# A change to a kernel

A Trainium2 kernel in raw Bass. Each change is traced through the code before it is run; then its result is given, and at the end why.

## The inputs

From the reference program:

~~~python
kernel_name = 'mk_seq_postln_d1_jaxref_r4_2083a7'
~~~

The reference program's inputs, by name, type and shape:

~~~text
L0_attn_x: float32 [8, 1024, 256]
L0_attn_ln_g: float32 [256]
L0_attn_ln_b: float32 [256]
L0_attn_w_qkv: float32 [768, 256]
L0_attn_b_qkv: float32 [768]
L0_attn_w_ent: float32 [1, 256]
L0_attn_b_ent: float32 [1]
L0_attn_w_out: float32 [256, 256]
L0_attn_b_out: float32 [256]
L0_ffn_w_gate: float32 [704, 256]
L0_ffn_w_up: float32 [704, 256]
L0_ffn_w_down: float32 [256, 704]
~~~

## The kernel

This version passes the check below. Parts that the changes do not touch are left out, as marked.

~~~python
from contextlib import ExitStack
import concourse.bass as bass
from concourse import mybir
F32 = mybir.dt.float32
BF16 = mybir.dt.bfloat16
I32 = mybir.dt.int32
ALU = mybir.AluOpType
ACT = mybir.ActivationFunctionType
X = mybir.AxisListType.X
P = 128
B, S, H = 8, 1024, 256
NH, HD = 16, 16
I = 704
BLOCK = 16
TOK = B * S
QUAD = 512
TT = QUAD // P
NQ = TOK // QUAD
KH = H // P
GH = 4
NG = NH // GH
KT = S // P
NB = I // BLOCK
IT = (I + P - 1) // P
IREST = I - (IT - 1) * P
HALF = I // 2
EXP_SCALE = HD ** -0.5 / 0.1
OUT_SCALE = 0.1
MASKED = -1e30
RMAGIC = 0x5F3759DF
C_ROUND = float(2 ** 22 + 4)
MIDS = ((5.0, 1), (3.5, 2), (2.5, 1), (1.75, 2), (1.25, 1), (0.75, 1), (0.25, 1))
Q_PARTS = (0, 0, 1, 1, 0, 2)
K_PARTS = (0, 1, 0, 1, 2, 0)
ROWS = HD * len(Q_PARTS)
MROWS = 3
RING = 4
def steps_of_group():
    out = []
    for qc in range(2):
        for kt in range(TT * (qc + 1)):
            first = max(QUAD * qc, P * kt)
            out.append((qc, kt, first, QUAD * (qc + 1) - first))
    return out
def chunks_of_head():
    out = []
    for qt in range(KT):
        n = P * (qt + 1)
        for k0 in range(0, n, QUAD):
            out.append((qt, k0, min(QUAD, n - k0)))
# ... lines 51 to 57 stand in the diff
    qk_d = nc.dram_tensor("qk_parts", [B * NG, 2, 3, GH * HD, S], BF16, kind="Internal").ap()
    v_d = nc.dram_tensor("v_padded", [B * NG, P, KT, GH * 32], F32, kind="Internal").ap()
    ctx = ExitStack()
    with ctx:
        def sb(name, shape, dt=F32, c=ctx):
            return c.enter_context(nc.sbuf_tensor(name, shape, dt))
        def sem(name, c=ctx):
            return c.enter_context(nc.semaphore(name))
        ident = sb("ident", [P, P])
        identb = sb("identb", [P, P], BF16)
        future = sb("future", [P, P], BF16)
        attn = sb("attn", [P, TOK // P, H])
        wgT = sb("wgT", [P, KH, I])
        wuT = sb("wuT", [P, KH, I])
        wdT = sb("wdT", [P, IT, H])
        phases = (constants, project, attention, weights, feed_forward)
        env = dict(locals())
        constants(nc, env)
        project(nc, env)
        attention(nc, env)
        weights(nc, env)
        feed_forward(nc, env)
def wait_apart(eng, sem, value, fence):
    eng.wait_ge(sem, value)
    if not isinstance(value, int):
        eng.sem_inc(fence, 1)
def before_last(n):
    return 0 if isinstance(n, int) and n == 0 else n - 1
class Chain:
    def __init__(self, eng, sem, base=0):
        self.eng, self.sem, self.base, self.n = eng, sem, base, 0
    def link(self, ins, fence=None):
        self.n += 1
        ins.then_inc(self.sem, 1)
        if fence:
            wait_apart(self.eng, self.sem, self.base + self.n, fence)
        else:
            self.eng.wait_ge(self.sem, self.base + self.n)
def inverse_root(dve, chain, var, eps, work, r):
    v, a, bits = work
    chain.link(dve.tensor_scalar(v, var, eps, None, ALU.add))
    chain.link(dve.tensor_single_scalar(bits, v.bitcast(I32), 1, ALU.logical_shift_right))
    chain.link(dve.tensor_scalar(r.bitcast(I32), bits, -1.0, float(RMAGIC), ALU.mult, ALU.add))
    for _ in range(3):
        chain.link(dve.tensor_tensor(a, r, r, ALU.mult))
        chain.link(dve.scalar_tensor_tensor(out=a, in0=a, scalar=-0.5, in1=v, op0=ALU.mult, op1=ALU.mult))
        chain.link(dve.scalar_tensor_tensor(out=r, in0=a, scalar=1.5, in1=r, op0=ALU.add, op1=ALU.mult))
ROOT_LINKS = 3 + 3 * 3
def constants(nc, env):
    ident, identb, future = env["ident"], env["identb"], env["future"]
    with nc.semaphore("const_step") as const_step, nc.Block() as block:
        @block.gpsimd
        def _(pool):
            ch = Chain(pool, const_step)
            ch.link(pool.memset(ident[:], 0.0))
            ch.link(pool.memset(future[:], 0.0))
            ch.link(pool.affine_select(out=ident[:], in_=ident[:], compare_op=ALU.not_equal, fill=1.0, base=0,
                                       pattern=[[-1, P]], channel_multiplier=1))
            ch.link(pool.affine_select(out=future[:], in_=future[:], compare_op=ALU.is_ge, fill=MASKED, base=0,
                                       pattern=[[-1, P]], channel_multiplier=1))
            ch.link(pool.tensor_copy(identb[:], ident[:]))
def project(nc, env):
    x_q, qk_d, v_d = env["x_q"], env["qk_d"], env["v_d"]
    ident = env["ident"]
    FT = 2 * NH * HD // P
    with ExitStack() as c:
        def sb(name, shape, dt=F32):
            return c.enter_context(nc.sbuf_tensor(name, shape, dt))
        def sem(name):
            return c.enter_context(nc.semaphore(name))
        def pair(name):
            return [sem(f"{name}_{u}") for u in range(2)]
# ... lines 130 to 138 left out
        mv = sb("mv", [P, TT, 2])
# ... lines 140 to 148 left out
        ps = [c.enter_context(nc.psum_tensor(f"ps{k}", [P, QUAD], F32)) for k in range(8)]
        T_BANK, QK_BANK, V_BANK = 0, 2, 6
# ... lines 151 to 154 left out
        step = sem("step")
# ... lines 156 to 173 left out
        with nc.Block() as block:
            @block.sync
            def _(sp):
                for dst, src in ((wqk[:], env["w_qkT"].rearrange("(k p) n -> p k n", p=P)),
# ... lines 178 to 181 left out
                    sp.dma_start(dst, src).then_inc(w_in, 16)
                def load(n, i, u):
                    sp.wait_ge(xn_ready, TT * n - TT)
                    sp.dma_start(xin[:, u], x_q[bass.ds(n, 1)].rearrange("o p t h -> (o p) t h")).then_inc(x_in[u], 16)
                for u in range(2):
                    sp.dma_start(xin[:, u], x_q[u]).then_inc(x_in[u], 16)
                def stores(i):
                    for u in range(2):
                        n = 2 * i + u
                        for ft in range(FT):
                            sp.wait_ge(part3, FT * n + ft + 1)
# ... lines 193 to 198 left out
                        sp.wait_ge(v_gated, TT * (n + 1))
# ... lines 200 to 204 left out
                with sp.Fori(0, NQ // 2 - 1) as i:
                    for u in range(2):
                        sp.wait_ge(xn_ready, TT * (2 * i + u + 1))
# ... lines 208 to 211 left out
                for u in range(2):
                    sp.wait_ge(qk_out[u], 16 * QK_DMAS * NQ // 2)
                    sp.wait_ge(v_out[u], 16 * V_DMAS * NQ // 2)
            @block.vector
            def _(dve):
                links = TT + TT + ROOT_LINKS
                fence = sem("dve_fence1")
                for u in range(2):
                    dve.memset(vp[:, u, :, :, HD:HD + 1], 1.0).then_inc(filled, 1)
                    dve.memset(vp[:, u, :, :, HD + 1:], 0.0).then_inc(filled, 1)
                dve.wait_ge(w_in, 16 * 7)
                dve.wait_ge(filled, 4)
                def norm(n, i, u):
# ... lines 225 to 232 left out
                    dve.scalar_tensor_tensor(out=nmr[:, u], in0=mv[:, :, 0], scalar=-1.0, in1=rstd[:, u],
                                             op0=ALU.mult, op1=ALU.mult).then_inc(norm_ready, 1)
                    dve.wait_ge(norm_ready, n + 1)
                    assert ch.n == links
                def split(n, i, u):
                    for ft in range(FT):
                        dve.wait_ge(part1, FT * n + ft + 1)
                        if ft >= 2:
                            dve.wait_ge(part3, FT * n + ft - 1)
                        else:
                            dve.wait_ge(part3, FT * n)
                        dve.scalar_tensor_tensor(out=rest[:, ft % 2], in0=ps[QK_BANK + ft][:], scalar=bqk[:, ft:ft + 1],
                                                 in1=parts[:, u, ft, 0], op0=ALU.add, op1=ALU.subtract
                                                 ).then_inc(rest_ready, 1)
                    dve.wait_ge(v_out[u], 16 * V_DMAS * i)
                    for t in range(TT):
                        dve.wait_ge(v_ps, TT * n + t + 1)
                        dve.tensor_tensor(vp[:, u, t, :, 0:HD],
                                          ps[V_BANK + t % 2][:, 0:H].rearrange("p (h d) -> p h d", d=HD),
                                          bv[:].rearrange("p (h d) -> p h d", d=HD), ALU.add).then_inc(v_ready, 1)
                    dve.wait_ge(g_ready, TT * (n + 1))
                    ch = Chain(dve, gate_step, 2 * n)
                    ch.link(dve.tensor_scalar(gate[:, u], gate[:, u], 1.0, None, ALU.add))
                    ch.link(dve.reciprocal(gate[:, u], gate[:, u]))
                    dve.tensor_scalar(gate[:, u], gate[:, u], 0.1, 2.0, ALU.max, ALU.min).then_inc(gate_ready, 1)
# ... lines 258 to 266 left out
            def _(pool):
                fence = sem("pool_fence1")
                def norm(n, i, u):
                    pool.wait_ge(xT_ps, KH * before_last(n))
                    wait_apart(pool, norm_ready, n + 1, fence)
                    for t in range(TT):
                        pool.tensor_scalar(xn[:, u, t], xin[:, u, t], rstd[:, u, t:t + 1], nmr[:, u, t:t + 1],
                                           ALU.mult, ALU.add).then_inc(xn_ready, 1)
                def split(n, i, u):
                    for ft in range(FT):
                        wait_apart(pool, rest_ready, FT * n + ft + 1, fence)
                        pool.tensor_scalar(parts[:, u, ft, 1], rest[:, ft % 2], 1.0, 0.0, ALU.mult, ALU.add
                                           ).then_inc(part2, 1)
                        pool.wait_ge(part2, FT * n + ft + 1)
                        pool.tensor_tensor(parts[:, u, ft, 2], rest[:, ft % 2], parts[:, u, ft, 1], ALU.subtract
                                           ).then_inc(part3, 1)
# ... lines 283 to 288 left out
                for u in range(2):
                    split(NQ - 2 + u, NQ // 2 - 1, u)
            @block.scalar
            def _(act):
# ... lines 293 to 295 left out
                def turn(n, i, u):
                    for f in range(KH):
# ... lines 298 to 300 left out
                        act.activation(xnT[:, u, f], ps[T_BANK + f][:], ACT.Identity, bias=lnb[:, f:f + 1],
                                       scale=lng[:, f:f + 1]).then_inc(xT_ready, 1)
                def split(n, i, u):
                    act.wait_ge(qk_out[u], 16 * QK_DMAS * i)
                    for ft in range(FT):
                        act.wait_ge(qk_ps, FT * n + ft + 1)
                        act.activation(parts[:, u, ft, 0], ps[QK_BANK + ft][:], ACT.Identity, bias=bqk[:, ft:ft + 1]
                                       ).then_inc(part1, 1)
                    for t in range(TT):
                        act.wait_ge(v_ready, TT * n + t + 1)
                        act.activation(gate[:, u, t:t + 1], ps[V_BANK + t % 2][:, H:H + 1], ACT.Exp,
                                       bias=nbe[:], scale=-1.0).then_inc(g_ready, 1)
                    act.wait_ge(gate_ready, n + 1)
                    for t in range(TT):
                        v = vp[:, u, t, :, 0:HD]
                        act.activation(v, v, ACT.Copy, scale=gate[:, u, t:t + 1]).then_inc(v_gated, 1)
                turn(0, 0, 0)
                with act.Fori(0, NQ // 2 - 1) as i:
                    for u in range(2):
                        turn(2 * i + u + 1, i + u, 1 - u)
                        split(2 * i + u, i, u)
                turn(NQ - 1, NQ // 2 - 1, 1)
                for u in range(2):
                    split(NQ - 2 + u, NQ // 2 - 1, u)
            @block.tensor
            def _(pe):
                pe.wait_ge(w_in, 16 * 7)
                def turn(n, u):
                    pe.wait_ge(xT_ready, KH * n)
                    for f in range(KH):
                        for t in range(TT):
                            if f == 0:
                                pe.wait_ge(xn_ready, TT * n + t + 1)
                            mm = pe.transpose(ps[T_BANK + f][:, t * P:(t + 1) * P], xn[:, u, t, f * P:(f + 1) * P],
                                              ident[:])
                        mm.then_inc(xT_ps, 1)
                def products(n, u):
                    pe.wait_ge(xT_ready, KH * (n + 1))
                    for ft in range(FT):
                        pe.wait_ge(rest_ready, FT * n)
                        for k in range(KH):
                            mm = pe.matmul(ps[QK_BANK + ft][:], wqk[:, k, ft * P:(ft + 1) * P], xnT[:, u, k],
                                           start=(k == 0), stop=(k == KH - 1))
                        mm.then_inc(qk_ps, 1)
                    for t in range(TT):
                        pe.wait_ge(g_ready, TT * n if t < 2 else TT * n + t - 1)
                        for k in range(KH):
                            mm = pe.matmul(ps[V_BANK + t % 2][:, 0:H + 1], xnT[:, u, k, t * P:(t + 1) * P], wve[:, k],
                                           start=(k == 0), stop=(k == KH - 1))
                        mm.then_inc(v_ps, 1)
                turn(0, 0)
                with pe.Fori(0, NQ // 2 - 1) as i:
                    for u in range(2):
                        turn(2 * i + u + 1, 1 - u)
                        products(2 * i + u, u)
                turn(NQ - 1, 1)
                for u in range(2):
                    products(NQ - 2 + u, u)
# ... lines 359 to 367 stand in the diff
        def sem(name):
            return c.enter_context(nc.semaphore(name))
        qp = sb("qp", [P, NG, GH, S], BF16)
        kp = sb("kp", [P, NG, GH, S], BF16)
        vg = sb("vg", [P, NG, KT, GH * 32])
        pt = sb("pt", [P, RING, GH, QUAD])
        mxc = sb("mxc", [P, 2, GH, NCH])
# ... lines 375 to 385 stand in the diff
        qk_in = [sem(f"qk_in{g}") for g in range(NG)]
        v_in = [sem(f"v_in{g}") for g in range(NG)]
# ... lines 388 to 418 stand in the diff
                sp.wait_ge(ones, NG)
                for g in range(NG):
# ... lines 421 to 600 stand in the diff
    with ExitStack() as c:
        def sb(name, shape, dt=F32):
            return c.enter_context(nc.sbuf_tensor(name, shape, dt))
        def sem(name):
            return c.enter_context(nc.semaphore(name))
        W = IT * H
        raw = sb("raw", [P, 3, W])
        mag = sb("mag", [P, W])
        over = sb("over", [P, W], BF16)
        acc = sb("acc", [P, W], BF16)
        mid = sb("mid", [P, W // BLOCK])
        scale = sb("scale", [P, 3, W // BLOCK])
        ps = [c.enter_context(nc.psum_tensor(f"wps{k}", [P, QUAD], F32)) for k in range(8)]
        raw_in = sem("raw_in")
        padded = sem("padded")
        step = sem("step3")
        fp4_ready = sem("fp4_ready")
        turned = sem("turned")
        copied = sem("copied")
        widths = (IT * H, IT * H, KH * I)
        def moves():
            out = []
            for m, dst in ((0, wgT), (1, wuT)):
                for k in range(KH):
                    for n0 in (0, TT):
                        n1 = min(n0 + TT, IT)
                        out.append((m, [(n * H + k * P, P, P if n < IT - 1 else IREST) for n in range(n0, n1)],
                                    dst[:, k, n0 * P:min(n1 * P, I)], P))
            for t in range(IT):
                w = P if t < IT - 1 else IREST
                out.append((2, [(n * I + t * P, w, P) for n in range(KH)], wdT[0:w, t, :], w))
            return out
        MOVES = moves()
        with nc.Block() as block:
            @block.sync
            def _(sp):
                sp.wait_ge(padded, 2)
                for m, w in ((0, env["w_gate"]), (1, env["w_up"])):
                    v = raw[:, m].rearrange("p (n h) -> p n h", h=H)
                    sp.dma_start(v[:, 0:IT - 1], w[0:(IT - 1) * P].rearrange("(n p) h -> p n h", p=P)).then_inc(raw_in, 16)
                    sp.dma_start(v[0:IREST, IT - 1], w[(IT - 1) * P:I]).then_inc(raw_in, 16)
                sp.dma_start(raw[:, 2, 0:KH * I].rearrange("p (n i) -> p n i", i=I),
                             env["w_down"].rearrange("(n p) i -> p n i", p=P)).then_inc(raw_in, 16)
            @block.gpsimd
            def _(pool):
# ... lines 646 to 648 left out
            def _(dve):
                dve.wait_ge(raw_in, 16 * 5)
                dve.wait_ge(padded, 2)
                ch = Chain(dve, step)
                for m in range(3):
                    w, n = widths[m], widths[m] // BLOCK
                    wide = lambda v: v.rearrange("p (n o) -> p n o", o=1).to_broadcast([P, n, BLOCK])
                    src, a, s, o = (v.rearrange("p (n b) -> p n b", b=BLOCK)
                                    for v in (raw[:, m, 0:w], mag[:, 0:w], acc[:, 0:w], over[:, 0:w]))
                    sc, mi = scale[:, m, 0:n], mid[:, 0:n]
                    ch.link(dve.tensor_reduce(sc, src, X, ALU.max, apply_absolute_value=True))
                    ch.link(dve.tensor_scalar(sc, sc, 1.0 / 6.0, 1e-12, ALU.mult, ALU.max))
                    ch.link(dve.tensor_single_scalar(mag[:, 0:w].bitcast(I32), raw[:, m, 0:w].bitcast(I32), 0x7FFFFFFF,
                                                     ALU.bitwise_and))
                    for k, (middle, times) in enumerate(MIDS):
                        ch.link(dve.tensor_scalar(mi, sc, middle, None, ALU.mult))
                        ch.link(dve.tensor_tensor(s if k == 0 else o, a, wide(mi), ALU.is_gt))
                        if k and times == 1:
                            ch.link(dve.tensor_tensor(s, s, o, ALU.add))
                        elif k:
                            ch.link(dve.scalar_tensor_tensor(out=s, in0=s, scalar=float(times), in1=o, op0=ALU.mult,
# ... lines 670 to 672 left out
                    dve.tensor_tensor(src, a, wide(sc), ALU.mult).then_inc(fp4_ready, 1)
                    dve.wait_ge(fp4_ready, m + 1)
            @block.tensor
            def _(pe):
                for k, (m, srcs, dst, rows) in enumerate(MOVES):
# ... lines 678 to 680 left out
                    at = 0
                    for col, w, n in srcs:
                        mm = pe.transpose(ps[k % 8][0:w, at:at + n], raw[0:n, m, col:col + w], ident[0:n, 0:n])
                        at += n
                    mm.then_inc(turned, 1)
            @block.scalar
            def _(act):
                for k, (m, srcs, dst, rows) in enumerate(MOVES):
                    act.wait_ge(turned, k + 1)
                    act.activation(dst, ps[k % 8][0:rows, 0:sum(n for _, _, n in srcs)], ACT.Copy).then_inc(copied, 1)
def feed_forward(nc, env):
    x_q, out_q = env["x_q"], env["out_q"]
    attn, ident, wgT, wuT, wdT = (env[k] for k in ("attn", "ident", "wgT", "wuT", "wdT"))
    PADI = IT * P
    with ExitStack() as c:
        def sb(name, shape, dt=F32):
            return c.enter_context(nc.sbuf_tensor(name, shape, dt))
        def sem(name):
            return c.enter_context(nc.semaphore(name))
        def pair(name):
            return [sem(f"{name}_{u}") for u in range(2)]
# ... lines 702 to 707 left out
        mv = sb("fmv", [P, TT, 2])
# ... lines 709 to 728 left out
        psum = c.enter_context(nc.psum_tensor("psum3", [P, 8, QUAD], F32))
        GATE, UP, TURN, MIX = 0, 2, 4, 6
# ... lines 731 to 733 left out
        step = sem("fstep")
# ... lines 735 to 755 left out
        def run(eng, body):
            body(-2, 0)
            body(-1, 1)
            with eng.Fori(0, NQ // 2 - 1) as i:
                for u in range(2):
                    body(2 * i + u, u)
            body(NQ - 2, 0)
            body(NQ - 1, 1)
# ... lines 764 to 767 left out
        with nc.Block() as block:
            @block.sync
            def _(sp):
                sp.dma_start(bo[:], env["b_out"].to_broadcast([P, H])).then_inc(bo_in, 16)
                sp.dma_start(woT[:], env["w_outT"].rearrange("(k p) n -> p k n", p=P)).then_inc(wo_in, 16)
                def body(n, u):
                    a, b, last = flags(n)
                    if a:
                        if not isinstance(n, int) or n >= 0:
                            sp.wait_ge(x2_ready, TT * (n + 1))
                        sp.dma_start(xres[:, u], x_q[bass.ds(n + 2, 1)].rearrange("o p t h -> (o p) t h")
                                     ).then_inc(x_in[u], 16)
                    if last:
                        sp.wait_ge(out_ready, TT * (n + 1))
# ... lines 782 to 784 left out
                for u in range(2):
                    sp.wait_ge(stored[u], 16 * NQ // 2)
            @block.tensor
            def _(pe):
                pe.wait_ge(wo_in, 16)
                def turn_xq(m):
# ... lines 791 to 794 left out
                    for f in range(KH):
                        for t in range(TT):
                            mm = pe.transpose(psum[:, MIX + f, t * P:(t + 1) * P],
                                              xq[:, t * H + f * P:t * H + (f + 1) * P], ident[:])
                        mm.then_inc(xqT_ps, 1)
                def turn_attn(m):
# ... lines 801 to 804 left out
                    for f in range(KH):
                        for t in range(TT):
                            mm = pe.transpose(psum[:, TURN + f, t * P:(t + 1) * P], an[:, t, f * P:(f + 1) * P], ident[:])
                        mm.then_inc(aT_ps, 1)
                def project_out(m):
                    pe.wait_ge(aT_ready, 2 * (m + 1))
                    pe.wait_ge(xqT_ready, 2 * m)
                    for p in range(2):
                        for t in (2 * p, 2 * p + 1):
                            for k in range(KH):
                                mm = pe.matmul(psum[:, MIX + p, (t % 2) * H:(t % 2 + 1) * H], aT[:, k, t * P:(t + 1) * P],
                                               woT[:, k], start=(k == 0), stop=(k == KH - 1))
                        mm.then_inc(op_ps, 1)
                def gate_up(m, t):
                    pe.wait_ge(xqT_ready, 2 * (m + 1))
                    pe.wait_ge(h_ready, TT * m + t)
                    for bank, w in ((GATE, wgT), (UP, wuT)):
                        for half in range(2):
                            for k in range(KH):
                                mm = pe.matmul(psum[:, bank + half, 0:HALF], xqT[:, k, t * P:(t + 1) * P],
                                               w[:, k, half * HALF:(half + 1) * HALF], start=(k == 0), stop=(k == KH - 1))
                    mm.then_inc(gu_ps, 1)
                def turn_h(m, t, u, a):
# ... lines 828 to 831 left out
                    for k in range(IT):
                        mm = pe.transpose(psum[:, TURN + k // TT, (k % TT) * P:(k % TT + 1) * P],
                                          hq[:, u, t, k * P:(k + 1) * P], ident[:])
                    mm.then_inc(hT_ps, 1)
                def down(m, t, a):
# ... lines 837 to 844 left out
                    for k in range(IT):
                        rows = P if k < IT - 1 else IREST
                        mm = pe.matmul(psum[:, MIX + t % 2, 0:H], hT[0:rows, t % 2, k * P:(k + 1) * P], wdT[0:rows, k],
                                       start=(k == 0), stop=(k == IT - 1))
                    mm.then_inc(d_ps, 1)
                def body(n, u):
                    a, b, last = flags(n)
# ... lines 852 to 867 left out
            def _(act):
# ... lines 869 to 871 left out
                def take_attn(m):
                    wait_apart(act, aT_ps, 2 * m, fence)
                    act.activation(an[:], attn[:, bass.ds(TT * m, TT)], ACT.Copy).then_inc(an_ready, 1)
                def size_h(n, t):
                    m = TT * (n + 1) + t
                    act.wait_ge(hy_ready, m + 1)
                    act.activation(hm[:, t % 2], h[:, t % 2], ACT.Abs, scale=C_ROUND).then_inc(hm_ready, 1)
                def body(n, u):
                    a, b, last = flags(n)
                    if a:
                        take_attn(n + 2)
                    if b:
                        for f in range(KH):
                            act.wait_ge(xqT_ps, 2 * (n + 1) + f + 1)
                            act.wait_ge(gu_ps, TT * (n + 1))
                            act.activation(xqT[:, f], psum[:, MIX + f], ACT.Copy).then_inc(xqT_ready, 1)
                    if a:
                        for f in range(KH):
                            act.wait_ge(aT_ps, 2 * (n + 2) + f + 1)
                            act.wait_ge(op_ps, 2 * (n + 2))
                            act.activation(aT[:, f], psum[:, TURN + f], ACT.Copy).then_inc(aT_ready, 1)
                    for t in range(TT):
# ... lines 894 to 900 left out
                        if a and t == 1:
                            act.wait_ge(xy_ready, n + 3)
                            act.activation(xm[:], xy[:], ACT.Abs, scale=C_ROUND).then_inc(xm_ready, 1)
                        if b and t:
                            size_h(n, t - 1)
                        if last:
# ... lines 907 to 909 left out
                            act.activation(hT[:, t % 2], psum[:, TURN:TURN + 2].rearrange("p a c -> p (a c)")[:, 0:PADI],
                                           ACT.Copy).then_inc(hT_ready, 1)
# ... lines 912 to 921 left out
            def _(pool):
# ... lines 923 to 926 left out
                def body(n, u):
                    a, b, last = flags(n)
# ... lines 929 to 931 left out
                    if a:
                        if isinstance(n, int) and n < 0:
                            pool.wait_ge(x_in[u], 16)
                        else:
                            pool.wait_ge(x_in[u], 16 * (n // 2 + 2) if isinstance(n, int) else 8 * (n - u) + 32)
# ... lines 937 to 939 left out
                        pool.tensor_tensor(blocks(xy[:]),
                                           attn[:, bass.ds(TT * (n + 2), TT)].rearrange("p t (k b) -> p (t k) b", b=BLOCK),
                                           spread(xi[:], NXB), ALU.mult).then_inc(xy_ready, 1)
# ... lines 943 to 971 left out
            def _(dve):
                fence = sem("dve_fence3")
                ALINKS = 2 * TT + ROOT_LINKS + 2 + 1
                BLINKS = TT * (2 + 1)
                CLINKS = 2 * TT + ROOT_LINKS
                def body(n, u):
                    a, b, last = flags(n)
                    base = ALINKS * min(n + 2, NQ) + BLINKS * min(max(n + 1, 0), NQ) + CLINKS * max(n, 0) \
# ... lines 980 to 1002 left out
                    if a:
                        dve.wait_ge(xr_ready, TT * (n + 3))
                        for p in range(2):
                            dve.wait_ge(op_ps, 2 * (n + 2) + p + 1)
                            dst = xres[:, u, 2 * p:2 * p + 2]
# ... lines 1008 to 1077 left out
~~~

## The check

Each version is built for the chip and then run in the instruction-level simulator with its race detector on. The run must end, and the outputs must be finite and agree with the reference within bounds. A version can fail by a data race, a semaphore race, a deadlock, NaN or inf, wrong values, a read of memory that it has not written, or a refusal by the build. The simulator fills memory that was never written with NaN and refuses most reads of bytes that still belong to an earlier tile.

## Change 1, to the kernel above

~~~diff
--- before.py
+++ after.py
@@ -51,7 +51,19 @@
     return out
 STEPS = steps_of_group()
 CHUNKS = chunks_of_head()
-NSTEP, NCH = len(STEPS), len(CHUNKS)
+NSTEP = len(STEPS)
+NCH = len(CHUNKS)
+assert NCH == NSTEP
+EARLY = 3
+def order_of_chunks():
+    left = list(range(NCH))
+    out = []
+    for slot in range(NCH):
+        w = STEPS[(slot - EARLY) % NSTEP][3]
+        out.append(next(c for c in left if CHUNKS[c][2] == w))
+        left.remove(out[-1])
+    return out
+ORDER = order_of_chunks()
 def build(nc, x, w_qkT, w_veT, b_qk, b_v, b_ent, ln_g, ln_b, w_outT, b_out, w_gate, w_up, w_down, out):
     x_q = x.rearrange("b s h -> (b s) h").rearrange("(n t p) h -> n p t h", p=P, t=TT)
     out_q = out.rearrange("b s h -> (b s) h").rearrange("(n t p) h -> n p t h", p=P, t=TT)
@@ -359,9 +371,11 @@
 def attention(nc, env):
     qk_d, v_d = env["qk_d"], env["v_d"]
     attn, ident, identb, future = (env[k] for k in ("attn", "ident", "identb", "future"))
-    PAIRS = GH // 2
-    UNITS = NSTEP * PAIRS
-    GCH = NCH * GH
+    EXPS = NSTEP * GH
+    PIECES = NCH * GH
+    BANKS = 3
+    assert EXPS % BANKS == 0 and PIECES % BANKS == 0
+    TURN0, TURN1 = TT + 2, 2
     with ExitStack() as c:
         def sb(name, shape, dt=F32):
             return c.enter_context(nc.sbuf_tensor(name, shape, dt))
@@ -375,11 +389,11 @@
         mtop = sb("mtop", [P, GH, KT // 2])
         mneg = sb("mneg", [P, GH * KT])
         mrest = sb("mrest", [GH * KT, P])
-        mT = sb("mT", [GH * KT, 3, P], BF16)
+        mT = sb("mT", [GH * KT, MROWS, P], BF16)
         oT = sb("oT", [P, 2, QUAD])
         rsum = sb("rsum", [P, TT, GH])
-        MX = [c.enter_context(nc.psum_tensor(f"mx{k}", [P, QUAD], F32)) for k in range(2)]
-        ST = [c.enter_context(nc.psum_tensor(f"st{k}", [P, 2, QUAD], F32)) for k in range(2)]
+        MX = [c.enter_context(nc.psum_tensor(f"mx{k}", [P, QUAD], F32)) for k in range(BANKS)]
+        ST = [c.enter_context(nc.psum_tensor(f"st{k}", [P, QUAD], F32)) for k in range(BANKS)]
         OO = c.enter_context(nc.psum_tensor("oo", [P, QUAD], F32))
         MISC = c.enter_context(nc.psum_tensor("misc", [P, QUAD], F32))
         ones = sem("ones")
@@ -388,31 +402,50 @@
         m_in = [sem(f"m_in{g}") for g in range(NG)]
         piece_ps = sem("piece_ps")
         piece_max = sem("piece_max")
-        step = sem("step2")
+        neg_step = sem("neg_step")
+        split_step = sem("split_step")
+        sum_step = sem("sum_step")
         mneg_ready = sem("mneg_ready")
         mT_ps = sem("mT_ps")
         mT_ready = sem("mT_ready")
         st_ps = sem("st_ps")
-        exp_done = [sem(f"exp_done{k}") for k in range(2)]
-        pv_done = [sem(f"pv_done{k}") for k in range(RING)]
-        o_ps = sem("o_ps")
+        exp_done = sem("exp_done")
+        pv_done = sem("pv_done")
         o_ready = sem("o_ready")
         oT_ps = sem("oT_ps")
         attn_ready = sem("attn_ready")
-        BESIDE = [GCH * (s + 1) // (NSTEP - 1) - GCH * s // (NSTEP - 1) if s < NSTEP - 1 else 0 for s in range(NSTEP)]
-        assert sum(BESIDE) == GCH
+        def run(eng, group):
+            group(0, 0, 2)
+            with eng.Fori(0, B - 1) as b:
+                for k in range(1, NG + 1):
+                    group(b, k, 2)
+            for k in range(1, NG):
+                group(B - 1, k, min(2, NG - 1 - k))
+        def groups(b, k, each, plus=0):
+            return b * (NG * each) + (k * each + plus)
+        def pieces_before(b, k, plus=0):
+            return (b + 1) * (NG * PIECES) + ((k - NG) * PIECES + plus)
+        def rounds(b, k, each):
+            return b * each + (k // NG + 1) * each
+        def first(b, k):
+            return isinstance(b, int) and b == 0 and k == 0
+        def beside(k, s, left):
+            ahead, slot = divmod(s + EARLY, NSTEP)
+            return (k + ahead + 1, slot) if left > ahead else None
         with nc.Block() as block:
             @block.sync
             def _(sp):
-                def loads(m, g):
+                def loads(b, k):
+                    g = k % NG
                     for dst, parts, w in ((qp, Q_PARTS, 0), (kp, K_PARTS, 1)):
                         for r, part in enumerate(parts):
-                            src = qk_d[bass.ds(NG * m + g, 1), w, part].rearrange("o (j d) t -> (o d) j t", d=HD)
+                            src = qk_d[bass.ds(groups(b, k, 1), 1), w, part].rearrange("o (j d) t -> (o d) j t", d=HD)
                             sp.dma_start(dst[r * HD:(r + 1) * HD, g], src).then_inc(qk_in[g], 16)
-                    sp.dma_start(vg[:, g], v_d[bass.ds(NG * m + g, 1)].rearrange("o p t c -> (o p) t c")
+                    sp.dma_start(vg[:, g], v_d[bass.ds(groups(b, k, 1), 1)].rearrange("o p t c -> (o p) t c")
                                  ).then_inc(v_in[g], 16)
-                def maxima(m, g):
-                    sp.wait_ge(mT_ready, NG * m + g + 1)
+                def maxima(b, k):
+                    g = k % NG
+                    sp.wait_ge(mT_ready, groups(b, k, 1, 1))
                     for r in range(MROWS):
                         sp.dma_start(qp[ROWS + r:ROWS + r + 1, g].rearrange("o j (t q) -> o (j t) q", q=P),
                                      mT[:, r, :]).then_inc(m_in[g], 16)
@@ -421,180 +454,183 @@
                     loads(0, g)
                 maxima(0, 0)
                 with sp.Fori(0, B - 1) as b:
-                    for g in range(NG):
-                        maxima(b if g < NG - 1 else b + 1, (g + 1) % NG)
-                        sp.wait_ge(pv_done[RING - 1], NSTEP // RING * (NG * b + g + 1))
-                        loads(b + 1, g)
-                for g in range(NG - 1):
-                    maxima(B - 1, g + 1)
+                    for k in range(NG):
+                        maxima(b, k + 1)
+                        sp.wait_ge(pv_done, groups(b, k + 1, NSTEP, RING))
+                        loads(b, k + NG)
+                for k in range(1, NG):
+                    maxima(B - 1, k)
             @block.tensor
             def _(pe):
-                def piece(m, g, k):
-                    j, ch = k % GH, k // GH
+                def piece(b, k, slot, j):
+                    g, i = k % NG, GH * slot + j
+                    ch = ORDER[slot]
                     qt, k0, w = CHUNKS[ch]
-                    n = GCH * (NG * m + g) + k
-                    if k == 0:
-                        pe.wait_ge(qk_in[g], 16 * 12 * (m + 1))
-                    if isinstance(n, int) and n < 2:
-                        pass
-                    else:
-                        pe.wait_ge(piece_max, n - 1)
+                    if i == 0:
+                        pe.wait_ge(qk_in[g], rounds(b, k, 16 * 2 * len(Q_PARTS)))
+                    pe.wait_ge(piece_max, pieces_before(b, k, i + 1))
                     diag = k0 + w == P * (qt + 1)
-                    mm = pe.matmul(MX[k % 2][:, 0:w], qp[0:ROWS, g, j, qt * P:(qt + 1) * P],
+                    mm = pe.matmul(MX[i % BANKS][:, 0:w], qp[0:ROWS, g, j, qt * P:(qt + 1) * P],
                                    kp[0:ROWS, g, j, k0:k0 + w], start=True, stop=not diag)
                     if diag:
-                        mm = pe.matmul(MX[k % 2][:, w - P:w], identb[:], future[:], start=False, stop=True)
+                        mm = pe.matmul(MX[i % BANKS][:, w - P:w], identb[:], future[:], start=False, stop=True)
                     mm.then_inc(piece_ps, 1)
-                def turn_maxima(n, first=False):
-                    pe.wait_ge(mneg_ready, n + 1)
-                    if not first:
-                        pe.wait_ge(attn_ready, 2 * n - 1)
+                def turn_maxima(b, k):
+                    pe.wait_ge(mneg_ready, groups(b, k, 1, 1))
+                    if not first(b, k):
+                        pe.wait_ge(attn_ready, groups(b, k, 2))
                     pe.transpose(MISC[0:GH * KT, 0:P], mneg[:], ident[:]).then_inc(mT_ps, 1)
-                def scores(m, g, s):
+                def scores(b, k, s, j):
                     qc, kt, q0, w = STEPS[s]
+                    g, i = k % NG, GH * s + j
+                    if i == 0:
+                        pe.wait_ge(m_in[g], rounds(b, k, 16 * MROWS))
+                    pe.wait_ge(exp_done, groups(b, k, EXPS, i + 1))
+                    bank = ST[i % BANKS]
+                    diag = q0 == kt * P
+                    mm = pe.matmul(bank[:, 0:w], kp[0:ROWS + MROWS, g, j, kt * P:(kt + 1) * P],
+                                   qp[0:ROWS + MROWS, g, j, q0:q0 + w], start=True, stop=not diag)
+                    if diag:
+                        mm = pe.matmul(bank[:, 0:P], future[:], identb[:], start=False, stop=True)
+                    mm.then_inc(st_ps, 1)
+                def sums(b, k, s):
+                    qc, kt, q0, w = STEPS[s]
+                    g = k % NG
                     if s == 0:
-                        pe.wait_ge(m_in[g], 16 * MROWS * (m + 1))
-                    for hp in range(PAIRS):
-                        v = PAIRS * s + hp
-                        pe.wait_ge(exp_done[hp], NSTEP * (NG * m + g) + s)
-                        for jj in range(2):
-                            mm = pe.matmul(ST[hp][:, jj, 0:w], kp[0:ROWS + MROWS, g, 2 * hp + jj, kt * P:(kt + 1) * P],
-                                           qp[0:ROWS + MROWS, g, 2 * hp + jj, q0:q0 + w], start=True,
-                                           stop=(q0 != kt * P))
-                            if q0 == kt * P:
-                                mm = pe.matmul(ST[hp][:, jj, 0:P], future[:], identb[:], start=False, stop=True)
-                        mm.then_inc(st_ps, 1)
-                def sums(m, g, s):
-                    qc, kt, q0, w = STEPS[s]
-                    n = NG * m + g
-                    if s == 0:
-                        pe.wait_ge(v_in[g], 16 * (m + 1))
+                        pe.wait_ge(v_in[g], rounds(b, k, 16))
                     if kt == 0:
-                        pe.wait_ge(o_ready, 2 * n + qc)
-                    for hp in range(PAIRS):
-                        pe.wait_ge(exp_done[hp], NSTEP * n + s + 1)
+                        pe.wait_ge(o_ready, groups(b, k, 2, qc + 1))
+                    pe.wait_ge(exp_done, groups(b, k, EXPS, BANKS + GH * (s + 1)))
                     at = q0 - QUAD * qc
                     last = kt == TT * (qc + 1) - 1
                     for j in range(GH):
                         mm = pe.matmul(OO[32 * j:32 * j + 32, at:at + w], vg[:, g, kt, 32 * j:32 * j + 32],
                                        pt[:, s % RING, j, 0:w], start=(kt == 0), stop=last)
-                    mm.then_inc(pv_done[s % RING], 1)
-                def turn_sums(n, qc, after_maxima):
-                    pe.wait_ge(o_ready, 2 * n + qc + 1)
-                    pe.wait_ge(attn_ready, 2 * n + qc)
-                    if after_maxima:
-                        pe.wait_ge(mT_ready, n + 2)
+                    mm.then_inc(pv_done, 1)
+                def turn_sums(b, k, qc, last=False):
+                    pe.wait_ge(o_ready, groups(b, k, 2, qc + 2))
+                    pe.wait_ge(attn_ready, groups(b, k, 2, qc + 1))
+                    pe.wait_ge(mT_ready, groups(b, k, 1, qc + (0 if last else 1)))
                     for t in range(TT):
                         mm = pe.transpose(MISC[:, t * P:(t + 1) * P], oT[:, qc, t * P:(t + 1) * P], ident[:])
                     mm.then_inc(oT_ps, 1)
-                def group(m, g, nxt):
-                    n = NG * m + g
-                    k = 0
+                def group(b, k, left):
                     for s in range(NSTEP):
-                        scores(m, g, s)
-                        if nxt:
-                            for _ in range(BESIDE[s]):
-                                piece(nxt[0], nxt[1], k)
-                                k += 1
-                        if s >= 1:
-                            sums(m, g, s - 1)
-                        if s == TT + 2:
-                            turn_sums(n, 0, False)
-                    if nxt:
-                        turn_maxima(n + 1)
-                    sums(m, g, NSTEP - 1)
-                    turn_sums(n, 1, bool(nxt))
-                for k in range(GCH):
-                    piece(0, 0, k)
-                turn_maxima(0, first=True)
-                with pe.Fori(0, B - 1) as b:
-                    for g in range(NG):
-                        group(b, g, (b, g + 1) if g < NG - 1 else (b + 1, 0))
-                for g in range(NG):
-                    group(B - 1, g, (B - 1, g + 1) if g < NG - 1 else None)
+                        at = beside(k, s, left)
+                        for j in range(GH):
+                            scores(b, k, s, j)
+                            if at:
+                                piece(b, *at, j)
+                        if s:
+                            sums(b, k, s - 1)
+                        elif not first(b, k):
+                            sums(b, k - 1, NSTEP - 1)
+                        if s == TURN1 and not first(b, k):
+                            turn_sums(b, k - 1, 1)
+                        if s == TURN0:
+                            turn_sums(b, k, 0)
+                        if s == NSTEP - EARLY and left:
+                            turn_maxima(b, k + 1)
+                pe.sem_inc(pv_done, RING)
+                pe.sem_inc(mT_ps, 1)
+                for i in range(PIECES):
+                    piece(0, 0, i // GH, i % GH)
+                turn_maxima(0, 0)
+                for i in range(EARLY * GH):
+                    piece(0, 1, i // GH, i % GH)
+                run(pe, group)
+                sums(B - 1, NG - 1, NSTEP - 1)
+                turn_sums(B - 1, NG - 1, 1, last=True)
             @block.scalar
             def _(act):
-                def group(m, g):
-                    n = NG * m + g
+                def take(b, k, qc):
+                    s = TT - 1 if qc == 0 else NSTEP - 1
+                    act.wait_ge(pv_done, groups(b, k, NSTEP, RING + s + 1))
+                    if not first(b, k):
+                        act.wait_ge(oT_ps, groups(b, k, 2, qc - 1))
+                    act.activation(oT[:, qc], OO[:], ACT.Copy).then_inc(o_ready, 1)
+                def group(b, k, left):
                     for s, (qc, kt, q0, w) in enumerate(STEPS):
-                        act.wait_ge(pv_done[s % RING], NSTEP // RING * n + s // RING)
-                        for hp in range(PAIRS):
-                            act.wait_ge(st_ps, UNITS * n + PAIRS * s + hp + 1)
-                            act.activation(pt[:, s % RING, 2 * hp:2 * hp + 2, 0:w], ST[hp][:, :, 0:w], ACT.Exp,
-                                           scale=EXP_SCALE).then_inc(exp_done[hp], 1)
-                with act.Fori(0, B) as b:
-                    for g in range(NG):
-                        group(b, g)
+                        act.wait_ge(pv_done, groups(b, k, NSTEP, s + 1))
+                        for j in range(GH):
+                            i = GH * s + j
+                            act.wait_ge(st_ps, groups(b, k, EXPS, i + 1))
+                            act.activation(pt[:, s % RING, j, 0:w], ST[i % BANKS][:, 0:w], ACT.Exp,
+                                           scale=EXP_SCALE).then_inc(exp_done, 1)
+                        if s == TT:
+                            take(b, k, 0)
+                        if s == 0 and not first(b, k):
+                            take(b, k - 1, 1)
+                act.sem_inc(exp_done, BANKS)
+                act.sem_inc(o_ready, 1)
+                run(act, group)
+                take(B - 1, NG - 1, 1)
             @block.gpsimd
             def _(pool):
                 for g in range(NG):
                     pool.memset(kp[ROWS:ROWS + MROWS, g], 1.0).then_inc(ones, 1)
             @block.vector
             def _(dve):
-                MLINKS, FLINKS = 5, 1
-                def pieces(m, g, ks):
-                    n = NG * m + g
-                    for k in ks:
-                        j, ch = k % GH, k // GH
-                        w = CHUNKS[ch][2]
-                        dve.wait_ge(piece_ps, GCH * n + k + 1)
-                        dve.tensor_reduce(mxc[:, g % 2, j, ch:ch + 1], MX[k % 2][:, 0:w], X, ALU.max
-                                          ).then_inc(piece_max, 1)
-                def maxima(m, g, ch):
-                    n = NG * m + g
-                    h = KT // 2
-                    dve.wait_ge(piece_max, GCH * (n + 1))
-                    dve.wait_ge(mT_ps, n)
+                half = KT // 2
+                def piece(b, k, slot, j):
+                    g, i = k % NG, GH * slot + j
+                    ch = ORDER[slot]
+                    dve.wait_ge(piece_ps, pieces_before(b, k, i + 1))
+                    dve.tensor_reduce(mxc[:, g % 2, j, ch:ch + 1], MX[i % BANKS][:, 0:CHUNKS[ch][2]], X, ALU.max
+                                      ).then_inc(piece_max, 1)
+                def negate(b, k):
+                    g = k % NG
+                    ch = Chain(dve, neg_step, groups(b, k, 2))
+                    dve.wait_ge(piece_max, pieces_before(b, k + 1, BANKS))
+                    dve.wait_ge(mT_ps, groups(b, k, 1, 1))
                     mv = mneg[:].rearrange("p (j t) -> p j t", j=GH)
-                    two = mxc[:, g % 2, :, h:].rearrange("p j (t a) -> p j t a", a=2)
+                    two = mxc[:, g % 2, :, half:].rearrange("p j (t a) -> p j t a", a=2)
                     ch.link(dve.tensor_tensor(mtop[:], two[:, :, :, 0], two[:, :, :, 1], ALU.max))
-                    ch.link(dve.tensor_scalar(mv[:, :, 0:h], mxc[:, g % 2, :, 0:h], -1.0, None, ALU.mult))
-                    dve.tensor_scalar(mv[:, :, h:], mtop[:], -1.0, None, ALU.mult).then_inc(mneg_ready, 1)
-                    dve.wait_ge(mT_ps, n + 1)
-                    dve.wait_ge(m_in[(g - 1) % NG], 16 * MROWS * (m + 1 if g else m))
+                    ch.link(dve.tensor_scalar(mv[:, :, 0:half], mxc[:, g % 2, :, 0:half], -1.0, None, ALU.mult))
+                    dve.tensor_scalar(mv[:, :, half:], mtop[:], -1.0, None, ALU.mult).then_inc(mneg_ready, 1)
+                def split(b, k):
+                    ch = Chain(dve, split_step, groups(b, k, 3))
+                    dve.wait_ge(mT_ps, groups(b, k, 1, 2))
+                    if not first(b, k):
+                        dve.wait_ge(m_in[(k - 1) % NG], rounds(b, k - 1, 16 * MROWS))
                     src = MISC[0:GH * KT, 0:P]
                     ch.link(dve.tensor_copy(mT[:, 0, :], src))
                     ch.link(dve.tensor_tensor(mrest[:], src, mT[:, 0, :], ALU.subtract))
                     ch.link(dve.tensor_copy(mT[:, 1, :], mrest[:]))
                     dve.tensor_tensor(mT[:, 2, :], mrest[:], mT[:, 1, :], ALU.subtract).then_inc(mT_ready, 1)
-                def take(n, qc):
-                    s = TT - 1 if qc == 0 else NSTEP - 1
-                    dve.wait_ge(pv_done[s % RING], NSTEP // RING * n + s // RING + 1)
-                    dve.tensor_copy(oT[:, qc], OO[:]).then_inc(o_ready, 1)
-                def finish(m, g, qc, ch):
-                    n = NG * m + g
-                    dve.wait_ge(oT_ps, 2 * n + qc + 1)
+                def finish(b, k, qc):
+                    g = k % NG
+                    dve.wait_ge(oT_ps, groups(b, k, 2, qc + 1))
                     o4 = MISC[:].rearrange("p (t j c) -> p t j c", t=TT, j=GH)
-                    ch.link(dve.reciprocal(rsum[:], o4[:, :, :, HD]))
-                    dst = attn[:, bass.ds(KT * m + TT * qc, TT), g * GH * HD:(g + 1) * GH * HD]
+                    Chain(dve, sum_step, groups(b, k, 2, qc)).link(dve.reciprocal(rsum[:], o4[:, :, :, HD]))
+                    dst = attn[:, bass.ds(b * KT + (k // NG * KT + TT * qc), TT), g * GH * HD:(g + 1) * GH * HD]
                     dve.tensor_tensor(dst.rearrange("p t (j d) -> p t j d", d=HD), o4[:, :, :, 0:HD],
                                       rsum[:].rearrange("p t (j o) -> p t j o", o=1).to_broadcast([P, TT, GH, HD]),
                                       ALU.mult).then_inc(attn_ready, 1)
-                def group(m, g, nxt):
-                    n = NG * m + g
-                    base = MLINKS * (n + 1) + 2 * FLINKS * n
-                    f1 = Chain(dve, step, base)
-                    k = 0
+                def group(b, k, left):
                     for s in range(NSTEP):
-                        if nxt:
-                            pieces(nxt[0], nxt[1], range(k, k + BESIDE[s]))
-                            k += BESIDE[s]
-                        if s == TT:
-                            take(n, 0)
-                        if s == TT + 2:
-                            finish(m, g, 0, f1)
-                    if nxt:
-                        maxima(nxt[0], nxt[1], f1)
-                        assert f1.n == MLINKS + FLINKS
-                    take(n, 1)
-                    finish(m, g, 1, f1)
-                pieces(0, 0, range(GCH))
-                maxima(0, 0, Chain(dve, step, 0))
-                with dve.Fori(0, B - 1) as b:
-                    for g in range(NG):
-                        group(b, g, (b, g + 1) if g < NG - 1 else (b + 1, 0))
-                for g in range(NG):
-                    group(B - 1, g, (B - 1, g + 1) if g < NG - 1 else None)
+                        at = beside(k, s, left)
+                        if at:
+                            for j in range(GH):
+                                piece(b, *at, j)
+                        if s == TURN1 and not first(b, k):
+                            finish(b, k - 1, 1)
+                        if s == TURN0:
+                            finish(b, k, 0)
+                        if left and s == NSTEP - EARLY - 1:
+                            negate(b, k + 1)
+                        if left and s == NSTEP - EARLY:
+                            split(b, k + 1)
+                dve.sem_inc(piece_max, BANKS)
+                dve.sem_inc(attn_ready, 1)
+                for i in range(PIECES):
+                    piece(0, 0, i // GH, i % GH)
+                negate(0, 0)
+                split(0, 0)
+                for i in range(EARLY * GH):
+                    piece(0, 1, i // GH, i % GH)
+                run(dve, group)
+                finish(B - 1, NG - 1, 1)
 def weights(nc, env):
     ident = env["ident"]
     wgT, wuT, wdT = env["wgT"], env["wuT"], env["wdT"]
~~~

### Trace

1. Hunks in order.
 - Constants: `NCH == NSTEP` asserted, `EARLY = 3`, `ORDER` maps a slot to a chunk.
 - Attention head: `EXPS`, `PIECES`, `BANKS = 3`, `TURN0 = 6`, `TURN1 = 2`.
 - Buffers: `MX` and `ST` become three one-bank tensors each; `OO` and `MISC` stay.
 - Semaphores: three DVE chains; `exp_done` and `pv_done` become single; `o_ps` goes; helpers `run`, `groups`, `pieces_before`, `rounds`, `first`, `beside`.
 - Sync: `loads` and `maxima` re-indexed by (b, k).
 - PE, ACT, DVE: pieces start 3 steps earlier, the tail of a group moves into the next one, and the `OO` to `oT` copy moves to ACT.

2. Tables. `STEPS` has 4 + 8 = 12 entries, widths 512, 384, 256, 128, then 512 five times, 384, 256, 128. `CHUNKS` has 4 + 8 = 12, widths 128, 256, 384, 512, 512, 128, 512, 256, 512, 384, 512, 512. Both hold six 512s and two each of 384, 256, 128, so `next(...)` always finds a chunk and `ORDER` is a permutation. `EXPS = PIECES = 48`, divisible by 3. PSUM: 3 + 3 + 1 + 1 = 8 banks of 2 KiB, exactly full. The retired `ST` pair held four banks and `MX` two, so the total is unchanged.

3. Group coverage. `run` does (0,0), then b = 0..6 with k = 1..4, then (7,1), (7,2), (7,3): 1 + 28 + 3 = 32. For k = 4, `k % NG` is 0 and `groups` gives 4b+4, the next batch. `beside`: s = 0..8 gives slots 3..11 of group k+1, s = 9..11 gives slots 0..2 of k+2. The prologue does all of (0,0) and slots 0..2 of (0,1). At the end `left` is 2, 1, 0, so group 31 gets slots 0..2 from k=1 and 3..11 from k=2. Every piece appears once, in the same order on PE and DVE.

4. `MX` reuse. Are the seeded counts right? `dve.sem_inc(piece_max, BANKS)` gives 3; piece N waits N+1, so reductions through N-3 are done, and its bank is N % 3 because 48 % 3 = 0. First: pieces 0, 1, 2 wait 1, 2, 3, met by the seed. `pieces_before(0,1,3)` is 192 - 144 + 3 = 51 = 3 + 48, all of group 0. For symbolic b the sum is 48(4b+k)+plus, and the negative constant is outweighed by (b+1)*192. Closed by `pe.wait_ge(piece_max, pieces_before(b, k, i + 1))`.

5. `ST` and `pt`. Score N waits exp_done N+1 with seed 3: exponentials through N-3 are done, same bank. ACT waits pv_done 12n+s+1 with seed 4, meaning 12n+s-3 sums: the sum that read ring slot s % 4 is done, and 12 % 4 = 0 keeps slots aligned across groups. `sums` waits `BANKS + GH * (s + 1)`, all four heads of step s. Each pv_done increment rides on the last of four matmuls, and the Trainium skill's TensorE page says matmuls start and complete in program order.

6. `OO` and `oT`. Could PE overwrite `OO` before ACT copies it? Sum with kt == 0 waits 2n+qc+1 with seed 1, so 2n+qc takes are done. ACT `take(b,k,0)` waits pv 12n+4+4, the four sums of qc 0; `take(b,k,1)` waits 12n+4+12. `oT[:, qc]` is rewritten after oT_ps reaches 2n+qc-1, which counts the turn of group n-1 with the same qc. For symbolic b at 0, k-1 = 0, qc = 1 the wait is 0, right because nothing used that slot. ACT may read PSUM and write SBUF, and the full 512 columns are written by kt = 0 of each qc. Closed.

7. `MISC` has three users per group: turn of (k-1,1) at s=2, turn of (k,0) at s=6, maxima of k+1 at s=9. The first waits attn_ready 2(n-1)+2 with seed 1, so finish(n-1,0) is done, and mT_ready n+1, so split(n) is done. The second waits 2n+1: all finishes of earlier groups. `turn_maxima` of index n+1 waits 2n+2: 2n+1 finishes, including (n,0). The last turn waits attn_ready 64 (63 finishes) and, with `last=True`, mT_ready 32. No engine pair can meet in that bank.

8. DVE state. `neg_step` gets 2 links a group, `split_step` 3, `sum_step` 1 per finish at base 2n+qc; the bases `groups(b, k, 2)`, `groups(b, k, 3)`, `groups(b, k, 2, qc)` agree. The skill's VectorE page warns that queue order does not make a same-engine read after write safe; each dependent pair here has a link wait, and `negate` waits all 48 reductions. `mxc` is indexed by parity: at s = 9 group k+2 writes k's parity, whose readers were linked in `negate(k)`, one group earlier. `rsum` is rewritten only after oT_ps, which follows the earlier finish's attn_ready. `mneg` waits mT_ps n+1 with seed 1, so n transposes. `mT` waits 48 per round on the previous group's `m_in`, which covers all three DMAs; for k-1 = 4 `rounds` gives 48(b+2), the right round.

9. Sync and DRAM loads. Could `loads(b, k + NG)` overwrite live `qp`, `kp`, `vg`? It waits pv_done 12(n+1)+4, every sum of group n, and scores and pieces of n come before those on PE. The maxima rows written by `maxima(b, k+1)` were last read by group n-3, which sync waited for earlier. `qk_in` rounds count 16*12 = 192, and a new round starts only after PE passed the old wait. The ones rows of `kp` are behind `sp.wait_ge(ones, NG)` and then `m_in`.

10. Deadlock. PE at s = 9 of group n needs loads of n+2, hence pv of n-2, finished at s = 0 of n-1; sync's intervening `maxima(n-1)` needs a split from group n-2. `maxima(n)` needs split(n) at s = 9 of n-1, before scores of n. Sync then waits pv of n-1, which PE supplies at s=0 of n after those scores. ACT takes (n-1,1) after step 0's exponentials, while PE runs scores 0 and then `sums(b, k - 1, NSTEP - 1)`; PE's sum (n,0) waits that take at s = 1. ACT takes (n,0) after step 4; PE issues sums(3) at s=4 and needs the take at s=5. DVE negates at s = 8 after slot 11, PE turns at s = 9 after its pieces, DVE splits after its own s = 9 pieces. No cycle.

11. Races on semaphores. Each of `exp_done`, `pv_done`, `o_ready`, `piece_max`, `attn_ready`, `mT_ps` is raised by one engine only, seed first. `attn` index tops out at 48+8+4 = 60, plus 4 = 64, the tensor's size. The semaphore count falls, and the largest value is 1539 where the old code reached 1536.

12. Weighing. No fault follows from the printed lines. The riskiest new access is the three-way sharing of `MISC` across the group boundary, closed by `pe.wait_ge(mT_ready, groups(b, k, 1, qc + (0 if last else 1)))` together with the attn_ready wait. What remains is builder behaviour on symbolic waits and multi-count `sem_inc`, of which one-count forms occur already. The forecast is a pass.

Verdict before the run: it passes the check (chance of passing: 88 in 100).

### Result

The version passed the check.

## Why change 1 passed

A near version failed with a data race:

~~~text
PsumBankConflict: PSUM bank conflict (core 0): PE WRITE(misc) and the earlier DVE READ(misc) both use PSUM bank 7, partitions 0-31, and nothing orders them: the earlier instruction is DVE instruction #2402 and engine PE is only synchronized with DVE instructions through #2400.
Prior Instruction I-7993 : DVE TensorTensor wait:S[sum_step]>=63 out=[dt.float32@attn_set+14528:[[16384, 128], [256, 4], [1, 64]]] in=[dt.float32@misc_set:[[512, 128], [32, 16], [1, 16]], dt.float32@rsum_set:[[16, 128], [1, 16], [0, 16]]] op=AluOpType.mult  update:S[attn_ready]++1
[cut]
~~~

From that version to this one:

~~~diff
--- before.py
+++ after.py
@@ -55,5 +55,5 @@
 NCH = len(CHUNKS)
 assert NCH == NSTEP
-EARLY = 2
+EARLY = 3
 def order_of_chunks():
     left = list(range(NCH))
@@ -508,8 +508,8 @@
                                        pt[:, s % RING, j, 0:w], start=(kt == 0), stop=last)
                     mm.then_inc(pv_done, 1)
-                def turn_sums(b, k, qc):
+                def turn_sums(b, k, qc, last=False):
                     pe.wait_ge(o_ready, groups(b, k, 2, qc + 2))
                     pe.wait_ge(attn_ready, groups(b, k, 2, qc + 1))
-                    pe.wait_ge(mT_ready, groups(b, k, 1, qc + 1))
+                    pe.wait_ge(mT_ready, groups(b, k, 1, qc + (0 if last else 1)))
                     for t in range(TT):
                         mm = pe.transpose(MISC[:, t * P:(t + 1) * P], oT[:, qc, t * P:(t + 1) * P], ident[:])
@@ -541,8 +541,5 @@
                 run(pe, group)
                 sums(B - 1, NG - 1, NSTEP - 1)
-                pe.wait_ge(o_ready, 2 * B * NG + 1)
-                for t in range(TT):
-                    mm = pe.transpose(MISC[:, t * P:(t + 1) * P], oT[:, 1, t * P:(t + 1) * P], ident[:])
-                mm.then_inc(oT_ps, 1)
+                turn_sums(B - 1, NG - 1, 1, last=True)
             @block.scalar
             def _(act):
~~~

The weak place is the last writer of `MISC`, after `run(pe, group)`. `turn_sums(B - 1, NG - 1, 1, last=True)` overwrites the bank that `finish` of group 31, qc 0, reads on DVE. With b = 7, k = 3, `pe.wait_ge(attn_ready, groups(b, k, 2, qc + 1))` demands 56 + 6 + 2 = 64. The seed gives 1, so 63 finishes are complete, that one included.

The near version replaced this call with transposes behind `pe.wait_ge(o_ready, 2 * B * NG + 1)` alone. Value 65 counts 64 ACT copies plus the seed, and proves nothing about that `finish` on DVE. The message shows the gap: a DVE TensorTensor reading `misc` after `sum_step`>=63, which is base 62 plus one link, so the multiply in that `finish`. PE was synchronized only through #2400; the read is #2402. The writer is not named by id, but is likely the first of those tail transposes.

`last=True` makes the shared function usable there: the ordinary mT_ready value would be 33, and only 32 splits exist, while the relaxed value is 32. The EARLY hunk does not bear on this.

The deciding rule is the PSUM skill page's: a PE write and a VectorE read of one bank and quadrant must be ordered. The message enforces it.

On a chip. No chip run of this version is shown, and a pass in the simulator leaves that open.

The trace in hindsight. The forecast was right. Step 7 decided it: "the last turn waits attn_ready 64 (63 finishes) and, with `last=True`, mT_ready 32" recounts correctly, and its attn_ready half is exactly what the near version lacked; mT_ready 32 is already waited on by PE at `turn_sums` of group 31, qc 0. Step 12 put the risk "across the group boundary", but names the attn_ready wait as well.

Step 11 is false in its terms: "tops out at 48+8+4 = 60". With b = 6, k = 4 only qc 0 is reached, giving 48+8+0 = 56; the top, 60, is 56+0+4 at b = 7. The bound of 64 stands.

The pass settles step 12's doubts on symbolic waits and multi-count `sem_inc` for the build and simulator. No step's verdict needed left-out lines.

To carry over. When a software-pipelined loop gets a hand-written tail that reuses a shared PSUM bank, check that the tail waits for the bank's last reader on every other engine, as the loop body does. A wait on the engine that produced the tail's input does not cover that reader when the reader is on another engine and the producer had not waited for it, directly or through others.
